# Linking of the split backward scans of the last conditioning job on VectorE, and a new division of the final pair-row sum between TensorE and VectorE

A Trainium2 kernel in raw Bass, reviewed for correctness before it was run.

## The reference

~~~python
import numpy as np
import jax
import jax.numpy as jnp
def _softmax(x, axis=-1):
    return jax.nn.softmax(x, axis=axis)
def _gelu(x):
    return jax.nn.gelu(x, approximate=True)
def _silu(x):
    return jax.nn.silu(x)
def _sigmoid(x):
    return jax.nn.sigmoid(x)
def _layernorm(x, axis=-1, eps=1e-05):
    m = jnp.mean(x, axis=axis, keepdims=True)
    v = jnp.var(x, axis=axis, keepdims=True)
    return (x - m) / jnp.sqrt(v + eps)
def _scatter_add(tgt, idx, src, axis=0):
    return tgt.at[idx].add(src)
def _segment_sum(src, seg, n):
    return jax.ops.segment_sum(src, seg, n)
kernel_name = 'mk_adaln_attn_ffn_d1_seqx_r8_65ba74'
def setup_inputs(seed: int=0):
    np.random.seed(seed)
    _w = jnp.asarray
    def _rec_inputs():
        import jax
        import jax.numpy as jnp
        _rk = jax.random.key(seed)
        x = -0.000125 + 0.9999 * jax.random.normal(jax.random.fold_in(_rk, 1), (4, 256, 256), jnp.float32)
        _lenS = 256 - jax.random.randint(jax.random.fold_in(_rk, 7), (4,), 0, max(1, 256 // 4) + 1, jnp.int32)
        _lenS2 = 256 - jax.random.randint(jax.random.fold_in(_rk, 8), (4,), 0, max(1, 256 // 4) + 1, jnp.int32)
        fside_BxSxS_0 = -1.52775e-05 + 0.999936 * jax.random.normal(jax.random.fold_in(_rk, 11), (4, 256, 256), jnp.float32)
        cond_512 = -5.03954e-05 + 1.00559 * jax.random.normal(jax.random.fold_in(_rk, 12), (4, 64), jnp.float32)
        return (x, fside_BxSxS_0, cond_512)
    x, fside_BxSxS_0, cond_512 = _rec_inputs()
    def _L0_cond_setup():
        import jax, jax.numpy as jnp
        from jax import lax
        import numpy as np
        B, T, C, TD = (8, 256, 256, 64)
        def _bi_wkv(r, k, v, w, u, time_emb):
            tf = jax.nn.sigmoid(jnp.sum(time_emb, axis=-1))[:, None, None]
            decay = jnp.exp(-jnp.exp(w.astype(jnp.float32)))[None, :] * (0.5 + 0.5 * tf[:, :, 0])
            kf = k.astype(jnp.float32)
            vf = v.astype(jnp.float32)
            ek = jnp.exp(jnp.minimum(kf, 30.0))
            ekv = ek * vf
            def step(carry, x):
                a, b = carry
                ekv_t, ek_t = x
                a = a * decay + ekv_t
                b = b * decay + ek_t
                return ((a, b), (a, b))
            ekv_t = jnp.swapaxes(ekv, 0, 1)
            ek_t = jnp.swapaxes(ek, 0, 1)
            init = (jnp.zeros_like(decay), jnp.zeros_like(decay))
            _, (nf, df) = lax.scan(step, init, (ekv_t, ek_t))
            _, (nb, db) = lax.scan(step, init, (ekv_t, ek_t), reverse=True)
            nf = jnp.swapaxes(nf, 0, 1)
            df = jnp.swapaxes(df, 0, 1)
            nb = jnp.swapaxes(nb, 0, 1)
            db = jnp.swapaxes(db, 0, 1)
            euk = jnp.exp(jnp.minimum(u.astype(jnp.float32)[None, None, :] + kf, 30.0))
            num = nf + nb - ekv + euk * vf
            den = df + db - ek + euk
            base = jax.nn.sigmoid(r.astype(jnp.float32)) * (num / jnp.maximum(den, 1e-08))
            out = base * (0.8 + 0.2 * tf)
            return out.astype(r.dtype)
        key = jax.random.key(seed)
        ks = jax.random.split(key, 6)
        return {'r': jax.random.normal(ks[0], (B, T, C), dtype=jnp.float32), 'k': jax.random.normal(ks[1], (B, T, C), dtype=jnp.float32), 'v': jax.random.normal(ks[2], (B, T, C), dtype=jnp.float32), 'w': jax.random.normal(ks[3], (C,), dtype=jnp.float32), 'u': jax.random.normal(ks[4], (C,), dtype=jnp.float32), 'time_emb': jax.random.normal(ks[5], (B, TD), dtype=jnp.float32)}
    _L0_cond_all = _L0_cond_setup()
    _L0_cond_in = {k: v for k, v in _L0_cond_all.items() if k in ('w', 'u')}
    del _L0_cond_all
    def _L0_attn_setup():
        import jax, jax.numpy as jnp
        import numpy as np
        H = 16
        HKV = 4
        HD = 128
        G = H // HKV
        key = jax.random.key(seed)
        ks = jax.random.split(key, 7)
        s = 0.02
        B, S, D = (2, 256, 256)
        return {'hidden_states': jax.random.normal(ks[0], (B, S, D), jnp.float32), 'Wq': jax.random.normal(ks[1], (D, H * HD), jnp.float32) * s, 'Wk': jax.random.normal(ks[2], (D, HKV * HD), jnp.float32) * s, 'Wv': jax.random.normal(ks[3], (D, HKV * HD), jnp.float32) * s, 'Wg': jax.random.normal(ks[4], (H * HD, HKV), jnp.float32) * s, 'Wd': jax.random.normal(ks[5], (HKV * HD, HKV), jnp.float32) * s, 'Wo': jax.random.normal(ks[6], (H * HD, D), jnp.float32) * s}
    _L0_attn_all = _L0_attn_setup()
    _L0_attn_in = {k: v for k, v in _L0_attn_all.items() if k in ('Wq', 'Wk', 'Wv', 'Wg', 'Wd', 'Wo')}
    del _L0_attn_all
    def _L0_cond2_setup():
        import jax, jax.numpy as jnp
        from jax import lax
        import numpy as np
        B, T, C, TD = (8, 256, 256, 64)
        def _bi_wkv(r, k, v, w, u, time_emb):
            tf = jax.nn.sigmoid(jnp.sum(time_emb, axis=-1))[:, None, None]
            decay = jnp.exp(-jnp.exp(w.astype(jnp.float32)))[None, :] * (0.5 + 0.5 * tf[:, :, 0])
            kf = k.astype(jnp.float32)
            vf = v.astype(jnp.float32)
            ek = jnp.exp(jnp.minimum(kf, 30.0))
            ekv = ek * vf
            def step(carry, x):
                a, b = carry
                ekv_t, ek_t = x
                a = a * decay + ekv_t
                b = b * decay + ek_t
                return ((a, b), (a, b))
            ekv_t = jnp.swapaxes(ekv, 0, 1)
            ek_t = jnp.swapaxes(ek, 0, 1)
            init = (jnp.zeros_like(decay), jnp.zeros_like(decay))
            _, (nf, df) = lax.scan(step, init, (ekv_t, ek_t))
            _, (nb, db) = lax.scan(step, init, (ekv_t, ek_t), reverse=True)
            nf = jnp.swapaxes(nf, 0, 1)
            df = jnp.swapaxes(df, 0, 1)
            nb = jnp.swapaxes(nb, 0, 1)
            db = jnp.swapaxes(db, 0, 1)
            euk = jnp.exp(jnp.minimum(u.astype(jnp.float32)[None, None, :] + kf, 30.0))
            num = nf + nb - ekv + euk * vf
            den = df + db - ek + euk
            base = jax.nn.sigmoid(r.astype(jnp.float32)) * (num / jnp.maximum(den, 1e-08))
            out = base * (0.8 + 0.2 * tf)
            return out.astype(r.dtype)
        key = jax.random.key(seed)
        ks = jax.random.split(key, 6)
        return {'r': jax.random.normal(ks[0], (B, T, C), dtype=jnp.float32), 'k': jax.random.normal(ks[1], (B, T, C), dtype=jnp.float32), 'v': jax.random.normal(ks[2], (B, T, C), dtype=jnp.float32), 'w': jax.random.normal(ks[3], (C,), dtype=jnp.float32), 'u': jax.random.normal(ks[4], (C,), dtype=jnp.float32), 'time_emb': jax.random.normal(ks[5], (B, TD), dtype=jnp.float32)}
    _L0_cond2_all = _L0_cond2_setup()
    _L0_cond2_in = {k: v for k, v in _L0_cond2_all.items() if k in ('w', 'u')}
    del _L0_cond2_all
    def _L0_ffn_setup():
        import jax, jax.numpy as jnp
        import numpy as np
        from jax import lax
        B, S, H = (2, 64, 256)
        I = 96
        E = 64
        K = 8
        key = jax.random.key(seed)
        k1, k2, k3, k4 = jax.random.split(key, 4)
        hidden_states = jax.random.normal(k1, (B, S, H), jnp.float32)
        gate_weight = jax.random.normal(k2, (E, H), jnp.float32) * 0.02
        gate_up_weights = jax.random.normal(k3, (E, H, 2 * I), jnp.float32) * 0.02
        down_weights = jax.random.normal(k4, (E, I, H), jnp.float32) * 0.02
        return {'hidden_states': hidden_states, 'gate_weight': gate_weight, 'gate_up_weights': gate_up_weights, 'down_weights': down_weights}
    _L0_ffn_all = _L0_ffn_setup()
    _L0_ffn_in = {k: v for k, v in _L0_ffn_all.items() if k in ('gate_weight', 'gate_up_weights', 'down_weights')}
    del _L0_ffn_all
    return {'x': x, 'fside_BxSxS_0': fside_BxSxS_0, 'cond_512': cond_512, 'L0_cond_w': _L0_cond_in['w'], 'L0_cond_u': _L0_cond_in['u'], 'L0_attn_Wq': _L0_attn_in['Wq'], 'L0_attn_Wk': _L0_attn_in['Wk'], 'L0_attn_Wv': _L0_attn_in['Wv'], 'L0_attn_Wg': _L0_attn_in['Wg'], 'L0_attn_Wd': _L0_attn_in['Wd'], 'L0_attn_Wo': _L0_attn_in['Wo'], 'L0_cond2_w': _L0_cond2_in['w'], 'L0_cond2_u': _L0_cond2_in['u'], 'L0_ffn_gate_weight': _L0_ffn_in['gate_weight'], 'L0_ffn_gate_up_weights': _L0_ffn_in['gate_up_weights'], 'L0_ffn_down_weights': _L0_ffn_in['down_weights']}
def reference(x, fside_BxSxS_0, cond_512, L0_cond_w, L0_cond_u, L0_attn_Wq, L0_attn_Wk, L0_attn_Wv, L0_attn_Wg, L0_attn_Wd, L0_attn_Wo, L0_cond2_w, L0_cond2_u, L0_ffn_gate_weight, L0_ffn_gate_up_weights, L0_ffn_down_weights):
    import jax
    import jax.numpy as jnp
    def _L0_cond_ref(r, k, v, w, u, time_emb):
        import jax, jax.numpy as jnp
        from jax import lax
        import numpy as np
        B, T, C, TD = (8, 256, 256, 64)
        def _bi_wkv(r, k, v, w, u, time_emb):
            tf = jax.nn.sigmoid(jnp.sum(time_emb, axis=-1))[:, None, None]
            decay = jnp.exp(-jnp.exp(w.astype(jnp.float32)))[None, :] * (0.5 + 0.5 * tf[:, :, 0])
            kf = k.astype(jnp.float32)
            vf = v.astype(jnp.float32)
            ek = jnp.exp(jnp.minimum(kf, 30.0))
            ekv = ek * vf
            def step(carry, x):
                a, b = carry
                ekv_t, ek_t = x
                a = a * decay + ekv_t
                b = b * decay + ek_t
                return ((a, b), (a, b))
            ekv_t = jnp.swapaxes(ekv, 0, 1)
            ek_t = jnp.swapaxes(ek, 0, 1)
            init = (jnp.zeros_like(decay), jnp.zeros_like(decay))
            _, (nf, df) = lax.scan(step, init, (ekv_t, ek_t))
            _, (nb, db) = lax.scan(step, init, (ekv_t, ek_t), reverse=True)
            nf = jnp.swapaxes(nf, 0, 1)
            df = jnp.swapaxes(df, 0, 1)
            nb = jnp.swapaxes(nb, 0, 1)
            db = jnp.swapaxes(db, 0, 1)
            euk = jnp.exp(jnp.minimum(u.astype(jnp.float32)[None, None, :] + kf, 30.0))
            num = nf + nb - ekv + euk * vf
            den = df + db - ek + euk
            base = jax.nn.sigmoid(r.astype(jnp.float32)) * (num / jnp.maximum(den, 1e-08))
            out = base * (0.8 + 0.2 * tf)
            return out.astype(r.dtype)
        return _bi_wkv(r, k, v, w, u, time_emb)
    def _L0_attn_ref(hidden_states, Wq, Wk, Wv, Wg, Wd, Wo):
        import jax, jax.numpy as jnp
        import numpy as np
        H = 16
        HKV = 4
        HD = 128
        G = H // HKV
        b, s, _ = hidden_states.shape
        scale = HD ** (-0.5)
        q_flat = hidden_states @ Wq
        k_flat = hidden_states @ Wk
        v_flat = hidden_states @ Wv
        gate = q_flat @ Wg
        delta = v_flat @ Wd
        bias = (jax.nn.sigmoid(gate) * delta).transpose(0, 2, 1)
        q = q_flat.reshape(b, s, HKV, G, HD).transpose(0, 2, 3, 1, 4)
        k = k_flat.reshape(b, s, HKV, HD).transpose(0, 2, 1, 3)
        v = v_flat.reshape(b, s, HKV, HD).transpose(0, 2, 1, 3)
        scores = jnp.einsum('bngqd,bnkd->bngqk', q, k) * scale
        logits = scores + bias[:, :, None, None, :]
        causal = jnp.tril(jnp.ones((s, s), dtype=bool))
        allowed = causal[None, None, None] & (bias > 0)[:, :, None, None, :]
        neg = jnp.finfo(logits.dtype).min
        logits = jnp.where(allowed, logits, neg)
        p = jax.nn.softmax(logits, axis=-1)
        o = jnp.einsum('bngqk,bnkd->bngqd', p, v)
        o = o.transpose(0, 3, 1, 2, 4).reshape(b, s, H * HD)
        return o @ Wo
    def _L0_cond2_ref(r, k, v, w, u, time_emb):
        import jax, jax.numpy as jnp
        from jax import lax
        import numpy as np
        B, T, C, TD = (8, 256, 256, 64)
        def _bi_wkv(r, k, v, w, u, time_emb):
            tf = jax.nn.sigmoid(jnp.sum(time_emb, axis=-1))[:, None, None]
            decay = jnp.exp(-jnp.exp(w.astype(jnp.float32)))[None, :] * (0.5 + 0.5 * tf[:, :, 0])
            kf = k.astype(jnp.float32)
            vf = v.astype(jnp.float32)
            ek = jnp.exp(jnp.minimum(kf, 30.0))
            ekv = ek * vf
            def step(carry, x):
                a, b = carry
                ekv_t, ek_t = x
                a = a * decay + ekv_t
                b = b * decay + ek_t
                return ((a, b), (a, b))
            ekv_t = jnp.swapaxes(ekv, 0, 1)
            ek_t = jnp.swapaxes(ek, 0, 1)
            init = (jnp.zeros_like(decay), jnp.zeros_like(decay))
            _, (nf, df) = lax.scan(step, init, (ekv_t, ek_t))
            _, (nb, db) = lax.scan(step, init, (ekv_t, ek_t), reverse=True)
            nf = jnp.swapaxes(nf, 0, 1)
            df = jnp.swapaxes(df, 0, 1)
            nb = jnp.swapaxes(nb, 0, 1)
            db = jnp.swapaxes(db, 0, 1)
            euk = jnp.exp(jnp.minimum(u.astype(jnp.float32)[None, None, :] + kf, 30.0))
            num = nf + nb - ekv + euk * vf
            den = df + db - ek + euk
            base = jax.nn.sigmoid(r.astype(jnp.float32)) * (num / jnp.maximum(den, 1e-08))
            out = base * (0.8 + 0.2 * tf)
            return out.astype(r.dtype)
        return _bi_wkv(r, k, v, w, u, time_emb)
    def _L0_ffn_ref(hidden_states, gate_weight, gate_up_weights, down_weights):
        import jax, jax.numpy as jnp
        import numpy as np
        from jax import lax
        B, S, H = (2, 64, 256)
        I = 96
        E = 64
        K = 8
        orig_shape = hidden_states.shape
        x = hidden_states.reshape(-1, H)
        T = x.shape[0]
        logits = x @ gate_weight.T
        probs = jax.nn.softmax(logits.astype(jnp.float32), axis=-1)
        routing_weights, selected_experts = lax.top_k(probs, K)
        wsum = routing_weights.sum(axis=-1, keepdims=True)
        wsum = jnp.where(wsum == 0, 1.0, wsum)
        routing_weights = (routing_weights / wsum).astype(x.dtype)
        combine = jnp.zeros((T, E), x.dtype).at[jnp.arange(T)[:, None], selected_experts].add(routing_weights)
        def body(acc, ws):
            wgu, wd, we = ws
            gu = x @ wgu
            gate, up = jnp.split(gu, 2, axis=-1)
            act = jax.nn.silu(gate) * up
            out = act @ wd
            return (acc + we[:, None] * out, None)
        init = jnp.zeros_like(x)
        final, _ = lax.scan(body, init, (gate_up_weights, down_weights, combine.T))
        return final.reshape(orig_shape)
    x = x + _L0_attn_ref(_L0_cond_ref(x, fside_BxSxS_0, fside_BxSxS_0, L0_cond_w, L0_cond_u, cond_512), L0_attn_Wq, L0_attn_Wk, L0_attn_Wv, L0_attn_Wg, L0_attn_Wd, L0_attn_Wo)
    x = x + _L0_ffn_ref(_L0_cond2_ref(x, fside_BxSxS_0, fside_BxSxS_0, L0_cond2_w, L0_cond2_u, cond_512), L0_ffn_gate_weight, L0_ffn_gate_up_weights, L0_ffn_down_weights)
    return x
_drawn_inputs = setup_inputs
def setup_inputs(seed=0):
    import zlib
    import numpy as np
    out = dict(_drawn_inputs(seed))
    spreads = {}
    factors = {'cond_512': 8.0,
     'L0_cond_u': 4.488,
     'L0_attn_Wq': 8.0,
     'L0_attn_Wk': 8.0,
     'L0_attn_Wg': 64.0,
     'L0_cond2_w': 8.0,
     'L0_cond2_u': 8.0,
     'L0_ffn_gate_weight': 8.0,
     'L0_ffn_gate_up_weights': 8.0,
     'L0_ffn_down_weights': 8.0}
    for name, (base, spread) in spreads.items():
        noise = np.random.default_rng([zlib.crc32(name.encode()), seed]).standard_normal(out[name].shape)
        drawn = base * np.exp(spread * noise) if base else spread * noise
        out[name] = jnp.asarray(drawn.astype(out[name].dtype))
    for name, factor in factors.items():
        out[name] = (out[name] * factor).astype(out[name].dtype)
    return out
~~~

## The kernel before

This version failed with a data race:

~~~text
RaceCondition: Single-core race (core 0)
READ(key_140) without proper synchronization with prior op WRITE(key_140) which is DVE instruction #626, but this READ is only synchronized with DVE instructions through #625.
Prior Instruction I-5115 : DVE TensorTensor wait:S[key_made]>=3 out=[dt.float32@key_140_set:[[128, 128], [1, 128]]] in=[dt.float32@key_140_set:[[128, 128], [1, 128]], dt.float32@picked_138_set:[[128, 128], [1, 128]]] op=AluOpType.mult  update:S[dve_seq]++1
Current Instruction I-5117 : DVE Max wait:S[dve_seq]>=118 out=[dt.float32@ktop_143_set+32:[[64, 128], [1, 8]]] in=[dt.float32@key_140_set:[[128, 128], [1, 64]]] 
~~~

Parts that the change does not touch are left out, as marked.

~~~python
from contextlib import ExitStack
import numpy as np
import concourse.bass as bass
from concourse import mybir
ALU = mybir.AluOpType
ACT = mybir.ActivationFunctionType
AX = mybir.AxisListType
F32 = mybir.dt.float32
F32R = mybir.dt.float32r
U32 = mybir.dt.uint32
I32 = mybir.dt.int32
SP_ENGINE = mybir.EngineType.SP
PE_ENGINE = mybir.EngineType.PE
ACT_ENGINE = mybir.EngineType.Activation
DVE_ENGINE = mybir.EngineType.DVE
P = 128
KIB = 1024
SLAB = 219 * KIB + 512
BIG = float(2.0 ** 100)
FLT_MIN = float(np.finfo(np.float32).tiny)
FLT_BIG = 3.0e38
EXP_CAP = 30.0
SIG_CAP = 88.0
BANK = 512
def adaln_attn_ffn(nc, x_t, side_t, cond, wu_t, wq_l, wk_l, wv_l, wq_t, wv_t, wgd_l, wo_l, gw_t, experts, out):
    _, NB, CC, T = side_t.shape
    C = CC * P
    NT = NB * T
    NTB = NT // P
    TB = T // P
    HD = P
    H = wq_l.shape[2] // HD
    KV = wk_l.shape[2] // HD
    G = H // KV
    NE = gw_t.shape[2]
    EW = experts.shape[2]
    I2 = (EW - C) // CC
    I = I2 // 2
    TD = cond.shape[1]
    TOPK = 8
    SCALE = float(HD) ** -0.5
    NU = NB * KV
    RW = C + 4
    CAP = NT
    HALF = NT // 2
    R = P // 2
    MORE = P
    NMORE = CAP // R - 1
    NROW = 10
    NCOPY = 4
    LOADS = 16
    PER = NE // LOADS
    NOUT = 6
    NPAIR = NT * TOPK
    assert C == 256 and T == 256 and G == 4 and NTB == 8 and TOPK == 8
    assert NE + (NT * TOPK - NE) // R <= NE + MORE and NE % (2 * LOADS) == 0
    bias_d = nc.dram_tensor("bias_rows", [NB, KV, T], F32, kind="Internal").ap()
    empty_d = nc.dram_tensor("empty_rows", [NB, KV, T], F32, kind="Internal").ap()
    slot_d = nc.dram_tensor("slot_rows", [NE * CAP, RW], F32, kind="Internal").ap()
    pair_d = nc.dram_tensor("pair_rows", [NPAIR, C], F32, kind="Internal").ap()
    with ExitStack() as ctx:
        slab_base = [0]
        slab = ctx.enter_context(nc.sbuf_tensor("slab", [P, SLAB // 4], F32))
# ... lines 64 to 66 left out
        def sem(name):
            return ctx.enter_context(nc.semaphore(name))
        ps = ctx.enter_context(nc.psum_tensor("ps", [P, 8, BANK], F32))
# ... lines 70 to 283 left out
        PARTS = 5
# ... lines 285 to 291 left out
        QUICK = NB - 2
# ... lines 293 to 302 left out
        LAST = (NTB - 2, NTB - 1)
        row_buf = lambda t: 2 if t == NTB - 1 else t % 2
        last_bank = (2, 5)
        HELD = NE - TOPK
        FIXED, EXTRA = NE // 2, MORE // 2
        SEQ = list(range(HELD // 2)) + list(range(FIXED, FIXED + EXTRA)) + list(range(HELD // 2, FIXED))
        NDBL = len(SEQ)
# ... lines 310 to 312 left out
        GROUPS = [[d] for d in range(TOPK // 2)] + [[d, d + 1] for d in range(TOPK // 2, NDBL, 2)]
        NG = len(GROUPS)
        group_of = {d: g for g, ds in enumerate(GROUPS) for d in ds}
        FIRST_EXTRA = SEQ.index(FIXED)
        LAST_EXTRA = FIRST_EXTRA + EXTRA - 1
        ROUNDS = [[g] for g in range(TOPK // 2)] + [[g, g + 1] for g in range(TOPK // 2, NG, 2)]
        NR = len(ROUNDS)
        TABLE_AT = 5
        IDLE = (5, 2, 3, 2)
        BY_ACT = (4, 6)
        AHEAD = 8
        late_two = free_scored + 7
        LATE_FROM, LATE_BEHIND, LATE_TWOS = 5, 9, (4, 3, 3)
# ... lines 326 to 333 left out
        HB = NTB // 2
        @block.sync
        def _(sp):
# ... lines 337 to 417 left out
            for r in range(TOPK):
# ... lines 419 to 423 left out
                for h in range(2):
                    sp.dma_start(pairs[r][:, h * HB:(h + 1) * HB],
                                 pair_d[k * NT:(k + 1) * NT].rearrange("(p b) c -> p b c", p=P)[:, h * HB:(h + 1) * HB]
                                 ).then_inc(pair_ld[r][h], 16)
            out_t = out.rearrange("b (j p) c -> p (b j) c", p=P)
            sp.wait_ge(y_ready, 1)
            sp.dma_start(out_t[:, 0:HB], x2tm[:, 0:HB]).then_inc(stored, 16)
            for i in range(2):
                sp.wait_ge(y_copied, i + 1)
                sp.dma_start(out_t[:, HB + 2 * i:HB + 2 * i + 2], pairs[0][:, HB + 2 * i:HB + 2 * i + 2]).then_inc(stored, 16)
            sp.wait_ge(stored, 48)
        @block.gpsimd
        def _(pool):
# ... lines 437 to 478 left out
            def send_rows(t, picks):
                r = rows[t % 2]
                for k in picks:
                    pool.wait_ge(rows_w, t * TOPK + k + 1)
                    nc.gpsimd.indirect_dma_start(
                        out=slot_d, out_offset=bass.IndirectOffsetOnAxis(ap=pair_slot[:, t, k:k + 1], axis=0),
                        in_=r[:, k, :], in_offset=None).then_inc(sent[t % 2], 16)
            def wq_low(n):
                pool.wait_ge(wq_hi, n + 1)
# ... lines 488 to 545 left out
            for j in range(TOPK):
                k = TOPK - 1 - j
                for i, t in enumerate(LAST):
                    pool.wait_ge(rows_x, t + 1)
                    pool.wait_ge(rows_w, TOPK * LAST[0] + 2 * j + i + 1)
                    nc.gpsimd.indirect_dma_start(
                        out=slot_d, out_offset=bass.IndirectOffsetOnAxis(ap=pair_slot[:, t, k:k + 1], axis=0),
                        in_=rows[row_buf(t)][:, k, :], in_offset=None).then_inc(last_sent[j], 16)
            for d in range(NDBL):
                pool.wait_ge(out_copied, group_of[d] + 1)
                if d >= NOUT:
                    pool.wait_ge(scattered[d % NOUT], 16 * (d // NOUT))
                nc.gpsimd.indirect_dma_start(
                    out=pair_d, out_offset=bass.IndirectOffsetOnAxis(ap=dest[:, d:d + 1], axis=0),
                    in_=out_rows(d), in_offset=None, bounds_check=NPAIR - 1, oob_is_err=False).then_inc(scattered[d % NOUT], 16)
        @block.scalar
        def _(act):
# ... lines 563 to 568 left out
            def proj_hi_part(j):
# ... lines 570 to 573 left out
                if kind == "Q":
                    p3 = p.rearrange("p (m t) -> p m t", m=2)
                    copy(qh[:, 2 * h:2 * h + 2, :], p3[:, :, P:T], -SCALE)
                    copy(qf[:, 2 * h:2 * h + 2, :], p3[:, :, 0:P], -SCALE).then_inc(proj_hi, 1)
                elif kind == "K":
                    if i:
                        act.wait_ge(scores, 3 * KV * i)
                    p3 = p.rearrange("p (m t) -> p m t", m=2)
                    copy(kf[:, 2 * h:2 * h + 2, :], p3[:, :, 0:P])
                    copy(kh[:, 2 * h:2 * h + 2, :], p3).then_inc(proj_hi, 1)
                elif kind == "V":
                    if h == 0:
                        copy(vf[i % 2][:, h, 0:BANK // 2], p[:, 0:BANK // 2]).then_inc(proj_hi, 1)
                    else:
                        copy(vf[i % 2][:, h, :], p)
                        copy(vh1[i % 2][:], p).then_inc(proj_hi, 1)
                elif kind == "G":
                    copy(gd[:], p[:, 0:TB * 2 * KV].rearrange("p (t e) -> p t e", t=TB)).then_inc(proj_hi, 1)
                    act.wait_ge(proj_lo, k + 1)
                    nc.scalar.activation(gs[:], ge[:], ACT.Exp).then_inc(gate_exp, 1)
                else:
                    if i > 0:
                        act.wait_ge(rows_stored, 32 * i)
                    copy(brow[:], p[0:8, 0:P]).then_inc(proj_hi, 1)
            def cond_exps(job):
                act.wait_ge(cond_in, job_no[job] + 1)
                nc.scalar.activation(ek[:], ek[:], ACT.Exp)
                nc.scalar.activation(euk[:], euk[:], ACT.Exp).then_inc(cond_exp, 1)
            def h_hi_part(b):
                act.wait_ge(h_full, b + 1)
                copy(hh[:, b % 2], hf[:, b % 2]).then_inc(h_hi, 1)
            def normalise(u, parts=slice(0, 2)):
                act.wait_ge(recips, u + 1)
                for lg, c in ((lg0, 0), (lg1, G))[parts]:
# ... lines 608 to 638 left out
            def fill_rows(t):
# ... lines 640 to 643 left out
                elif sent_ahead(t):
                    act.wait_ge(sent[t % 2], sent_ahead(t))
                copy(rows[row_buf(t)][:, :, 0:C], ps[:, turn_bank(t), 0:C].unsqueeze(1).to_broadcast([P, TOPK, C])).then_inc(rows_x, 1)
            act.wait_ge(tf_sum, 1)
            nc.scalar.activation(tf[:], tfsum[:], ACT.Sigmoid).then_inc(tf_ready, 1)
# ... lines 649 to 657 left out
            def wq_high(n):
                act.wait_ge(ld_wq, 16)
                w = slice(n * G * HD, (n + 1) * G * HD)
                copy(wqh[:, :, w], wq_raw[:, :, w]).then_inc(wq_hi, 1)
            act.wait_ge(gate_mix, 1)
            copy(gmix[:], ps[0:KV, 7, :].rearrange("p (s c) -> p s c", s=2)).then_inc(gmix_out, 1)
            act.wait_ge(gmix_turned, 1)
            copy(wgd[:].rearrange("p c (s n) -> p s c n", s=2),
# ... lines 666 to 681 left out
            for u in range(NU):
                n = u % KV
                early, late = round_parts(u)
                for i in range(3):
                    act.wait_ge(pt_done, 3 * u + i + 1)
                    copy(pt[i][:], ps[:, turned_bank[i], :]).then_inc(pt_copied, 1)
                    if u == NU - 1 and i == 0:
                        fill_rows(TB * QUICK + 1)
# ... lines 690 to 709 left out
                for i in range(2):
                    act.wait_ge(ot_done, 2 * u + i + 1)
                    copy(oT[:, :, i * P:(i + 1) * P], ps[:, 5 + i, :].rearrange("p (g q) -> p g q", g=G)).then_inc(ot_copied, 1)
                for j in projs[nq:] if n == 2 else []:
                    proj_hi_part(j)
# ... lines 715 to 722 left out
                for c, jb, part in late:
                    if part == 0 and (c, jb) == jobs[-1]:
                        cond_exps((c, jb))
                if u + 2 < NU:
# ... lines 727 to 729 left out
                for c, jb, part in late:
                    if part == 0 and (c, jb) != jobs[-1]:
                        cond_exps((c, jb))
                    if part == 4 and c == 0:
# ... lines 734 to 742 left out
            def copy_turned(a):
                n = len(GROUPS[a])
                act.wait_ge(at_done, a + 1)
                if a >= 2:
                    act.wait_ge(dn_done, a - 1)
                copy(aT[a % 2][0:I, 0:n, :], ps[0:I, 4 + a % 2, 0:n * P].rearrange("p (k t) -> p k t", k=n)).then_inc(at_copied, 1)
            def silu(u):
                n = len(GROUPS[u])
# ... lines 751 to 755 left out
            def copy_out(a):
# ... lines 757 to 762 left out
                if n == 1:
                    copy(out_rows(d), ps[:, 6 + a % 2, 0:C]).then_inc(out_copied, 1)
                else:
                    copy(eout[:, d % NOUT:d % NOUT + n, :], ps[:, 6 + a % 2, 0:n * C].rearrange("p (k c) -> p k c", k=n)
                         ).then_inc(out_copied, 1)
            def load_two(i):
# ... lines 769 to 772 left out
            def copy_down(g):
                for d in GROUPS[g]:
# ... lines 775 to 783 left out
                    if m % AHEAD == 0:
                        _, o8 = nc.values_load_multi_w_load_instructions(
                            t_off[0:1, 1, m:m + AHEAD], engines=[ACT_ENGINE], min_val=0, max_val=(NE - 1) * EW,
                            skip_runtime_bounds_check_because="each is 0 or an expert's number times the width of its weights")
                        for k in range(AHEAD):
                            dn_off[m + k] = o8[k]
                    if m >= NCOPY:
                        act.wait_ge(dn_done, group_of[FIRST_EXTRA + m - NCOPY] + 1)
                    copy(copy_dn[m % NCOPY][0:I], wts[0:I, bass.ds(dn_off[m] + CC * I2, C)]).then_inc(dn_copied, 1)
            for k in range(NTB // 2):
                act.wait_ge(x2_turned, k + 1)
                copy(x2tm[:, 2 * k:2 * k + 2, :], ps[:, 6 + k % 2, :].rearrange("p (t c) -> p t c", t=2)).then_inc(x2_copied, 1)
            def load_own_rows(d):
                for h in range(2):
                    first = (2 * SEQ[d] + h) * CAP
                    nc.scalar.dma_start(xrow[d][h * R:(h + 1) * R], slot_d[first:first + R, :]).then_inc(rows_ld[d], 16)
            next_two = late_two
            for g in range(NR + 2):
                if g == 3:
                    act.wait_ge(last_sent[TOPK - 2], 16 * len(LAST))
                    act.wait_ge(last_sent[TOPK - 1], 16 * len(LAST))
                    act.wait_ge(x2_turned, NTB // 2)
                    for d in BY_ACT:
                        load_own_rows(d)
                us = ROUNDS[g - 1] if 1 <= g <= NR else []
                outs = ROUNDS[g - 2] if g >= 2 else []
                if g == LATE_FROM:
                    act.wait_ge(rows_ld[LATE_BEHIND], 32)
                if LATE_FROM <= g < LATE_FROM + len(LATE_TWOS):
                    for i in range(next_two, next_two + LATE_TWOS[g - LATE_FROM]):
                        load_two(i)
                    next_two += LATE_TWOS[g - LATE_FROM]
                for a in outs:
                    copy_turned(a)
                for u in us:
                    silu(u)
                for a in outs:
                    copy_out(a)
                for u in us:
                    copy_down(u)
            for i in range(2):
                act.wait_ge(pe_folded, i + 1)
                copy(pairs[0][:, HB + 2 * i:HB + 2 * i + 2], ps[:, i, :].rearrange("p (b c) -> p b c", b=2)).then_inc(y_copied, 1)
        @block.vector
        def _(dve):
            seq = [0]
            def link(ins):
                seq[0] += 1
                ins.then_inc(dve_seq, 1)
                dve.wait_ge(dve_seq, seq[0])
            V = nc.vector
            f32 = lambda a: a.bitcast(F32)
            def cond_part(c, b, part):
                n = job_no[(c, b)]
                v = vT[:, :, b * T:(b + 1) * T]
                d = lambda cc: decay[:, c, cc, b:b + 1]
                if part == 0:
                    dve.wait_ge(ld_side[b], 16)
                    V.tensor_scalar(ek[:], v, EXP_CAP, None, ALU.min)
                    for cc in range(CC):
                        ucol = wu[:, 4 * c + 2 + cc:4 * c + 3 + cc]
                        ins = V.tensor_scalar(euk[:, cc, :], v[:, cc, :], ucol, EXP_CAP, ALU.add, ALU.min)
                    ins.then_inc(cond_in, 1)
                elif part == 1:
                    dve.wait_ge(cond_exp, n + 1)
                    link(V.tensor_tensor(ekv[:], ek[:], v, ALU.mult))
                    for cc in range(CC):
# ... lines 851 to 853 left out
                    link(ins)
                elif part == 2:
                    for cc in range(CC):
                        ins = scan_back(c, b, cc)
                    join_scans(c, b, ins)
                elif part == 3:
                    dve.wait_ge(cond_sum, 2 * n + 1)
                    link(V.tensor_scalar(df[:], df[:], 1e-8, None, ALU.max))
                    link(V.reciprocal(df[:], df[:]))
                else:
                    dve.wait_ge(cond_sum, 2 * (n + 1))
                    if c == 0:
                        link(V.scalar_tensor_tensor(out=nf[:], in0=nf[:], scalar=ofac[:, b:b + 1], in1=df[:], op0=ALU.mult, op1=ALU.mult))
                        dve.wait_ge(sig_ready, b + 1)
                        V.tensor_tensor(hf[:, b % 2], nf[:], sig[:, :, b * T:(b + 1) * T], ALU.mult).then_inc(h_full, 1)
                    else:
                        link(V.scalar_tensor_tensor(out=sig[:, :, b * T:(b + 1) * T], in0=nf[:], scalar=ofac[:, b:b + 1], in1=df[:], op0=ALU.mult, op1=ALU.mult))
            def rev(a):
                return a[:, ::-1]
            def scan_back(c, b, cc):
                dd = decay[:, c, cc, b:b + 1].to_broadcast([P, T])
                V.tensor_tensor_scan(out=rev(nb_[:, cc, 0:T]), data0=dd, data1=rev(ekv[:, cc, :]), initial=0.0, op0=ALU.mult, op1=ALU.add)
                return V.tensor_tensor_scan(out=rev(db_[:, cc, 0:T]), data0=dd, data1=rev(ek[:, cc, :]), initial=0.0, op0=ALU.mult, op1=ALU.add)
            def join_scans(c, b, scanned):
                link(scanned)
                for cc in range(CC):
                    dd = decay[:, c, cc, b:b + 1]
                    V.scalar_tensor_tensor(out=nf[:, cc, :], in0=nb_[:, cc, 1:T + 1], scalar=dd, in1=nf[:, cc, :], op0=ALU.mult, op1=ALU.add)
                    ins = V.scalar_tensor_tensor(out=df[:, cc, :], in0=db_[:, cc, 1:T + 1], scalar=dd, in1=df[:, cc, :], op0=ALU.mult, op1=ALU.add)
                ins.then_inc(cond_scan, 1)
            def h_lo_part(b):
                dve.wait_ge(h_hi, b + 1)
                V.tensor_tensor(hl[:, b % 2], hf[:, b % 2], f32(hh[:, b % 2]), ALU.subtract).then_inc(h_lo, 1)
            def proj_lo_part(j):
                kind, i, h = j
                k = order[j]
                dve.wait_ge(proj_hi, k + 1)
                p = ps[:, k % 2, :]
                if kind == "Q":
                    s_ = slice(2 * h, 2 * h + 2)
                    V.scalar_tensor_tensor(out=ql[:, s_, :], in0=p.rearrange("p (m t) -> p m t", m=2)[:, :, P:T], scalar=-SCALE,
                                           in1=f32(qh[:, s_, :]), op0=ALU.mult, op1=ALU.subtract).then_inc(proj_lo, 1)
                elif kind == "K":
                    s_ = slice(2 * h, 2 * h + 2)
                    V.tensor_tensor(kl[:, s_, :], p.rearrange("p (m t) -> p m t", m=2), f32(kh[:, s_, :]),
                                    ALU.subtract).then_inc(proj_lo, 1)
                elif kind == "V":
                    if h == 0:
                        V.tensor_copy(vf[i % 2][:, h, BANK // 2:BANK], p[:, BANK // 2:BANK]).then_inc(proj_lo, 1)
                    else:
                        V.tensor_tensor(vl1[i % 2][:], p, f32(vh1[i % 2][:]), ALU.subtract).then_inc(proj_lo, 1)
                elif kind == "G":
                    V.tensor_scalar(ge[:], gd[:, :, 0:KV], -1.0, SIG_CAP, ALU.mult, ALU.min).then_inc(proj_lo, 1)
                    dve.wait_ge(gate_exp, i + 1)
                    link(V.tensor_scalar(gs[:], gs[:], 1.0, None, ALU.add))
                    link(V.reciprocal(gs[:], gs[:]))
                    link(V.scalar_tensor_tensor(out=gs[:], in0=gs[:], scalar=FLT_MIN, in1=gs[:], op0=ALU.is_ge, op1=ALU.mult))
# ... lines 911 to 942 left out
            def route_h(b):
                dve.wait_ge(sig2_ready, b + 1)
                s_ = slice(b * T, (b + 1) * T)
                V.tensor_tensor(vT[:, :, s_], vT[:, :, s_], sig[:, :, s_], ALU.mult).then_inc(h2_full, 1)
            def route_shift(b):
# ... lines 948 to 950 left out
            def route_pick(b):
# ... lines 952 to 958 left out
                link(ins)
                link(V.tensor_scalar(picked[:], rrep[:], 0.0, None, ALU.is_lt))
                for t in range(TB):
                    n = TB * b + t
# ... lines 963 to 974 left out
            def route_slots(b):
                for t in range(TB):
                    ins = V.max(ktop[:, TB * b + t, :], key[:, t, :])
                link(ins)
                hs = slice(TB * b, TB * (b + 1))
                link(V.tensor_scalar(pair_slot[:, hs], ktop[:, hs], -1.0, None, ALU.add))
            def route_rows(n):
                t = n % TB
# ... lines 983 to 1000 left out
            for c in range(2):
                for cc in range(CC):
                    ins = V.tensor_scalar(decay[:, c, cc, :], dfac[:], edec[:, c, cc:cc + 1], None, ALU.mult)
            link(ins)
            cond_part(0, 0, 1)
            scan_back(0, 0, 0)
            link(scan_back(0, 0, 1))
            for acc, scanned in ((df, db_), (nf, nb_)):
                for cc in range(CC):
                    ins = V.scalar_tensor_tensor(out=acc[:, cc, :], in0=scanned[:, cc, 1:T + 1], scalar=decay[:, 0, cc, 0:1],
                                                 in1=acc[:, cc, :], op0=ALU.mult, op1=ALU.add)
            link(ins)
            link(V.tensor_tensor(df[:], df[:], euk[:], ALU.add))
            V.tensor_scalar(df[:], df[:], 1e-8, None, ALU.max).then_inc(cond_scan, 1)
            dve.wait_ge(cond_scan, 1)
            link(V.reciprocal(df[:], df[:]))
# ... lines 1017 to 1026 left out
            make_logits(0)
            scan_back(0, 1, 0)
            for j in first_projs[8:]:
                proj_lo_part(j)
            row_sums(0)
            join_scans(0, 1, scan_back(0, 1, 1))
            make_logits(1)
            cond_part(0, 1, 3)
            cond_part(0, 1, 4)
            for u in range(NU):
# ... lines 1037 to 1040 left out
                for part in early:
                    if part == (*jobs[-1], 1):
                        cond_part(*part)
                if 0 < u < NU - 2:
# ... lines 1045 to 1049 left out
                nq = 0 if u + 2 >= NU else 2
                for j in projs[:2]:
                    proj_lo_part(j)
                for c in routed_slow(u, 1):
                    route_shift(c)
                for c in routed_quick(u, 1):
                    route_pick(c)
                for part in early:
                    if part != (*jobs[-1], 1):
                        cond_part(*part)
                if u == 0:
                    row_sums(1)
                for j in projs[2:nq]:
                    proj_lo_part(j)
                for c in routed_slow(u, 2):
                    route_key(c)
                for j in projs[nq:]:
                    proj_lo_part(j)
                if u + 2 < NU:
                    make_logits(u + 2)
                for c in routed_quick(u, 0):
                    route_h(c)
                if u == NU - 3:
                    for cc in range(CC):
                        scanned = scan_back(*jobs[-1], cc)
                for c in routed_quick(u + 1, 2):
                    route_key(c)
                    route_slots(c)
                if u == NU - 3:
                    row_sums(u + 2)
                for c in routed_quick(u + 1, 2):
                    for t in sent_in(u):
                        route_rows(t)
                if u == NU - 3:
                    join_scans(*jobs[-1], scanned)
                for part in late:
                    if part != (*jobs[-1], 2):
                        cond_part(*part)
                if u == NU - 1:
                    dve.wait_ge(out_done, NB)
                    xs = xT[:, :, b * T:(b + 1) * T]
                    link(V.tensor_tensor(xs, ps[:, 7, :].rearrange("p (m t) -> p m t", m=CC), xs, ALU.add))
                elif n == KV - 1:
                    dve.wait_ge(out_done, b + 1)
                    xs = xT[:, :, b * T:(b + 1) * T]
                    V.tensor_tensor(xs, ps[:, 7, :].rearrange("p (m t) -> p m t", m=CC), xs, ALU.add).then_inc(x_added, 1)
                if u == 0:
                    h_lo_part(1)
                for c, jb, part in early + late:
                    if part == 4 and c == 0:
                        h_lo_part(jb)
                if u + 2 < NU:
                    for c in routed_slow(u, 2):
                        route_slots(c)
                    for t in sent_in(u):
                        if not quick_block(t):
                            route_rows(t)
                for c in routed_slow(u, 1):
                    route_pick(c)
                for c in routed_slow(u, 0):
                    route_h(c)
            last_ps = lambda i: ps[:, last_bank[i], 0:NE]
            last_cols = lambda i: slice(LAST[i] * P, (LAST[i] + 1) * P)
            def add_block(i):
                dve.wait_ge(out_done, NB + i + 1)
# ... lines 1115 to 1120 left out
            def shift_block(i):
                dve.wait_ge(rt_logits, NB + i)
                link(V.tensor_reduce(rmx[:, i:i + 1], last_ps(i), AX.X, ALU.max))
                V.tensor_scalar(rl[:, i, :], last_ps(i), rmx[:, i:i + 1], None, ALU.subtract).then_inc(rt_shift, 1)
            def slots_block(i):
                dve.wait_ge(pos_done, NB + i)
# ... lines 1127 to 1130 left out
                link(V.max(ktop[:, LAST[i], :], key[:, i, :]))
                link(V.tensor_scalar(pair_slot[:, LAST[i], :], ktop[:, LAST[i], :], -1.0, None, ALU.add))
            def last_hit(m):
                j, i = divmod(m, len(LAST))
# ... lines 1135 to 1160 left out
            flat = lambda a: a.rearrange("p e i -> p (e i)")
            part = lambda h: slice(h * R, (h + 1) * R)
            for h in range(2):
                ins = V.tensor_scalar(valid[part(h), 0:FIXED], ps[part(h), 0, h:NE:2], row_in[part(h), 0:1], None, ALU.is_gt)
            link(ins)
            link(V.tensor_scalar(to_dump[:, 0:FIXED], valid[:, 0:FIXED], 1.0, dump_p[:, 0:1], ALU.is_lt, ALU.mult))
# ... lines 1167 to 1169 left out
            def tile_table(step):
                if step == 0:
                    V.tensor_scalar(t_num[:], t_left[:], float(R), None, ALU.min)
                    link(V.tensor_scalar(t_has[:], t_left[:], 0.0, None, ALU.is_gt))
                elif step == 1:
                    V.tensor_tensor_scan(out=flat(t_left[:]), data0=ones[:, 0:1].to_broadcast([P, NE * NMORE]), data1=flat(t_has[:]),
# ... lines 1176 to 1184 left out
                else:
# ... lines 1186 to 1188 left out
                    for h in range(2):
                        ins = V.tensor_scalar(valid[part(h), FIXED:FIXED + EXTRA], ps[part(h), 5, P + h:2 * P:2], row_back[part(h), 0:1],
                                              None, ALU.is_gt)
                    link(ins)
                    V.tensor_scalar(to_dump[:, FIXED:FIXED + EXTRA], valid[:, FIXED:FIXED + EXTRA], 1.0, dump_p[:, 0:1], ALU.is_lt,
# ... lines 1194 to 1218 left out
            def copy_gate_up(g):
                for d in GROUPS[g]:
# ... lines 1221 to 1227 left out
                    if m % AHEAD == 0:
                        _, o8 = nc.values_load_multi_w_load_instructions(
                            t_off[0:1, 1, m:m + AHEAD], engines=[DVE_ENGINE], min_val=0, max_val=(NE - 1) * EW,
                            skip_runtime_bounds_check_because="each is 0 or an expert's number times the width of its weights")
                        for k in range(AHEAD):
                            gu_off[m + k] = o8[k]
# ... lines 1234 to 1240 left out
                    find_rows(x)
                us = ROUNDS[g - 1] if g else []
                for k in range(max(len(us), len(ins_))):
                    if k < len(us):
                        dve.wait_ge(dest_ready, us[k] + 1)
                        weigh(us[k])
                    if k < len(ins_):
                        copy_gate_up(ins_[k])
                if g == TABLE_AT:
                    tile_table(5)
                if g == 0:
                    tile_table(0)
                    tile_table(1)
                elif g == 1:
                    tile_table(2)
                    tile_table(3)
                elif g == 2:
                    tile_table(4)
            for r in range(TOPK):
                dve.wait_ge(pair_ld[r][0], pair_landing)
                ins = V.tensor_tensor(x2tm[:, 0:HB], x2tm[:, 0:HB], pairs[r][:, 0:HB], ALU.add)
                if r + 1 < TOPK:
                    link(ins)
            ins.then_inc(y_ready, 1)
        @block.tensor
        def _(pe):
            def mm3(o_, a, b_, start, stop):
                nc.tensor.matmul(o_, a[0], b_[0], start=start, stop=False)
                nc.tensor.matmul(o_, a[0], b_[1], start=False, stop=False)
                return nc.tensor.matmul(o_, a[1], b_[0], start=False, stop=stop)
            T_ = lambda o_, i_, n=P: nc.tensor.transpose(o_, i_, ident[0:n, 0:n])
            pe.wait_ge(ld_wgd, 16)
            for m in range(H):
                if m % G == 0:
                    pe.wait_ge(ld_wtq[m // G], 16)
                nc.tensor.matmul(ps[0:KV, 7, 0:C], wgd_sb[:, m, :], wT[:, m, :], start=(m == 0), stop=(m == H - 1))
            pe.wait_ge(ld_wvt, 16)
            for m in range(KV):
                ins = nc.tensor.matmul(ps[0:KV, 7, C:2 * C], wgd_sb[:, H + m, :], wvT[:, m, :], start=(m == 0), stop=(m == KV - 1))
            ins.then_inc(gate_mix, 1)
            pe.wait_ge(ident_ready, 2)
            pe.wait_ge(gmix_out, 1)
            for j in range(2 * CC):
                ins = T_(ps[:, 6, j * KV:(j + 1) * KV], gmix[:, j // CC, j % CC * P:(j % CC + 1) * P], KV)
            ins.then_inc(gmix_turned, 1)
            def proj(j):
                kind, i, h = j
                k = order[j]
                b = i // KV if kind == "Q" else i
# ... lines 1290 to 1317 left out
                else:
# ... lines 1319 to 1321 left out
                    for m in range(2):
                        head = (i % KV) * G + 2 * h + m
                        for cc in range(CC):
                            s_ = slice(head * HD, (head + 1) * HD)
                            ins = mm3(p[:, m * T:(m + 1) * T], (wqh[:, cc, s_], wql[:, cc, s_]), (hh[:, b % 2, cc, :], hl[:, b % 2, cc, :]),
                                      cc == 0, cc == CC - 1)
# ... lines 1328 to 1363 left out
            def weigh_values(u):
                b, n = divmod(u, KV)
                hd = slice(n * HD, (n + 1) * HD)
                vals, rest = vf[b % 2], (vh1[b % 2], vl1[b % 2])
                pe.wait_ge(pt_copied, 3 * u + 1)
# ... lines 1369 to 1515 left out
            def gate_up(u):
                for d in GROUPS[u]:
# ... lines 1518 to 1522 left out
                    if 0 <= m and m % AHEAD == 0:
                        _, o8 = nc.values_load_multi_w_load_instructions(
                            t_off[0:1, 0, m:m + AHEAD], engines=[PE_ENGINE], min_val=0, max_val=(NE - 1) * EW,
                            skip_runtime_bounds_check_because="each is 0 or an expert's number times the width of its weights")
                        for k in range(AHEAD):
                            off_of[m + k] = o8[k]
# ... lines 1529 to 1567 left out
                        ins = nc.tensor.matmul(ps[h * R:(h + 1) * R, 6 + a % 2, k * C:(k + 1) * C], aT[a % 2][0:I, k, h * R:(h + 1) * R], moving,
                                               start=True, stop=True)
                ins.then_inc(dn_done, 1)
            def keep_clock(n):
                for _ in range(n):
                    nc.tensor.matmul(ps[:, 5, :], ident[:], x2tm[:, 0:2, :].rearrange("p t c -> p (t c)"), start=True, stop=True)
            for g in range(NR + 2):
                outs = ROUNDS[g - 2] if g >= 2 else []
                if g < len(IDLE):
                    keep_clock(IDLE[g])
                for x in ROUNDS[g] if g < NR else []:
                    turn_rows(x)
                for a in outs:
                    turn_act(a)
                for u in ROUNDS[g - 1] if 1 <= g <= NR else []:
                    gate_up(u)
                for a in outs:
                    down(a)
                if g == TABLE_AT:
                    pe.wait_ge(cols_ready, 1)
                    pe.wait_ge(at_copied, g - 1)
                    for k in range(3):
                        ins = T_(ps[:, 5, k * P:(k + 1) * P], t_cols[:, k:k + 1].to_broadcast([P, P]))
                    ins.then_inc(cols_turned, 1)
            for r in range(-1, TOPK):
                if r >= 0:
                    pe.wait_ge(pair_ld[r][1], pair_landing)
                for i in range(2):
                    terms = x2tm if r < 0 else pairs[r]
                    ins = nc.tensor.matmul(ps[:, i, :], ident[:], terms[:, HB + 2 * i:HB + 2 * i + 2].rearrange("p b c -> p (b c)"),
                                           start=(r < 0), stop=(r == TOPK - 1))
                    if r == TOPK - 1:
                        ins.then_inc(pe_folded, 1)
_INS = ['x_t', 'side_t', 'cond_512', 'wu_t', 'wq_l', 'wk_l', 'wv_l', 'wq_t', 'wv_t', 'wgd_l', 'wo_l', 'gw_t', 'experts']
_OUTS = [((4, 256, 256), 'float32')]
def laid_out(np_, inputs):
    by_row = lambda a: np_.ascontiguousarray(np_.reshape(a, (a.shape[0] // P, P, a.shape[1])).transpose(1, 0, 2))
    turned = lambda a: np_.ascontiguousarray(np_.transpose(a, (0, 2, 1)).reshape(a.shape[0], -1, P, a.shape[1]).transpose(2, 0, 1, 3))
    vecs = [inputs["L0_cond_w"], inputs["L0_cond_u"], inputs["L0_cond2_w"], inputs["L0_cond2_u"]]
    return {
        "x_t": by_row(np_.reshape(inputs["x"], (-1, inputs["x"].shape[2])).T),
        "side_t": turned(inputs["fside_BxSxS_0"]),
        "wu_t": np_.ascontiguousarray(np_.stack([np_.reshape(v, (-1, P)) for v in vecs]).reshape(-1, P).T),
        "wq_l": by_row(inputs["L0_attn_Wq"]),
        "wk_l": by_row(inputs["L0_attn_Wk"]),
        "wv_l": by_row(inputs["L0_attn_Wv"]),
        "wq_t": by_row(inputs["L0_attn_Wq"].T),
        "wv_t": by_row(inputs["L0_attn_Wv"].T),
        "wgd_l": by_row(np_.concatenate([inputs["L0_attn_Wg"], inputs["L0_attn_Wd"]])),
        "wo_l": by_row(inputs["L0_attn_Wo"]),
        "gw_t": by_row(inputs["L0_ffn_gate_weight"].T),
    }
def kernel(**inputs):
    import numpy as _np
    import concourse.bacc as _bacc
    from concourse import mybir as _mybir
# ... lines 1624 to 1633 left out
    for name in _INS:
        a = _np.ascontiguousarray(inputs[name])
        arrays[f"in_{name}_dram"] = a
        args.append(nc.dram_tensor(f"in_{name}_dram", a.shape, _mybir.dt.from_np(a.dtype), kind="ExternalInput").ap())
    for i, (shape, dtype) in enumerate(_OUTS):
        dt = _mybir.dt.from_np(_np.dtype(dtype))
        args.append(nc.dram_tensor(f"out_{i}_dram", shape, dt, kind="ExternalOutput").ap())
# ... lines 1641 to 1644 left out
~~~

## The change

The backward scans of the last conditioning job are issued early so that routing work can sit between them and the join. They are now linked into VectorE's own sequence semaphore where they are issued, and the join is told that no further link is needed. At the tail, TensorE folds the second half of the tokens over the residual and the first seven pair buffers in PSUM. VectorE then adds the eighth pair buffer while it evacuates PSUM, which replaces that buffer's fold matmul plus a ScalarE copy.

~~~diff
--- before.py
+++ after.py
@@ -820,11 +820,8 @@
                 for a in outs:
                     copy_out(a)
                 for u in us:
                     copy_down(u)
-            for i in range(2):
-                act.wait_ge(pe_folded, i + 1)
-                copy(pairs[0][:, HB + 2 * i:HB + 2 * i + 2], ps[:, i, :].rearrange("p (b c) -> p b c", b=2)).then_inc(y_copied, 1)
         @block.vector
         def _(dve):
             seq = [0]
             def link(ins):
@@ -874,9 +871,10 @@
                 dd = decay[:, c, cc, b:b + 1].to_broadcast([P, T])
                 V.tensor_tensor_scan(out=rev(nb_[:, cc, 0:T]), data0=dd, data1=rev(ekv[:, cc, :]), initial=0.0, op0=ALU.mult, op1=ALU.add)
                 return V.tensor_tensor_scan(out=rev(db_[:, cc, 0:T]), data0=dd, data1=rev(ek[:, cc, :]), initial=0.0, op0=ALU.mult, op1=ALU.add)
             def join_scans(c, b, scanned):
-                link(scanned)
+                if scanned is not None:
+                    link(scanned)
                 for cc in range(CC):
                     dd = decay[:, c, cc, b:b + 1]
                     V.scalar_tensor_tensor(out=nf[:, cc, :], in0=nb_[:, cc, 1:T + 1], scalar=dd, in1=nf[:, cc, :], op0=ALU.mult, op1=ALU.add)
                     ins = V.scalar_tensor_tensor(out=df[:, cc, :], in0=db_[:, cc, 1:T + 1], scalar=dd, in1=df[:, cc, :], op0=ALU.mult, op1=ALU.add)
@@ -1070,9 +1068,10 @@
                 for c in routed_quick(u, 0):
                     route_h(c)
                 if u == NU - 3:
                     for cc in range(CC):
-                        scanned = scan_back(*jobs[-1], cc)
+                        ins = scan_back(*jobs[-1], cc)
+                    link(ins)
                 for c in routed_quick(u + 1, 2):
                     route_key(c)
                     route_slots(c)
                 if u == NU - 3:
@@ -1080,9 +1079,9 @@
                 for c in routed_quick(u + 1, 2):
                     for t in sent_in(u):
                         route_rows(t)
                 if u == NU - 3:
-                    join_scans(*jobs[-1], scanned)
+                    join_scans(*jobs[-1], None)
                 for part in late:
                     if part != (*jobs[-1], 2):
                         cond_part(*part)
                 if u == NU - 1:
@@ -1261,8 +1260,14 @@
                 ins = V.tensor_tensor(x2tm[:, 0:HB], x2tm[:, 0:HB], pairs[r][:, 0:HB], ALU.add)
                 if r + 1 < TOPK:
                     link(ins)
             ins.then_inc(y_ready, 1)
+            dve.wait_ge(pair_ld[TOPK - 1][1], pair_landing)
+            for i in range(2):
+                dve.wait_ge(pe_folded, i + 1)
+                blocks = slice(HB + 2 * i, HB + 2 * i + 2)
+                V.tensor_tensor(pairs[0][:, blocks], ps[:, i, :].rearrange("p (b c) -> p b c", b=2), pairs[TOPK - 1][:, blocks],
+                                ALU.add).then_inc(y_copied, 1)
         @block.tensor
         def _(pe):
             def mm3(o_, a, b_, start, stop):
                 nc.tensor.matmul(o_, a[0], b_[0], start=start, stop=False)
@@ -1588,16 +1593,16 @@
                     pe.wait_ge(at_copied, g - 1)
                     for k in range(3):
                         ins = T_(ps[:, 5, k * P:(k + 1) * P], t_cols[:, k:k + 1].to_broadcast([P, P]))
                     ins.then_inc(cols_turned, 1)
-            for r in range(-1, TOPK):
+            for r in range(-1, TOPK - 1):
                 if r >= 0:
                     pe.wait_ge(pair_ld[r][1], pair_landing)
                 for i in range(2):
                     terms = x2tm if r < 0 else pairs[r]
                     ins = nc.tensor.matmul(ps[:, i, :], ident[:], terms[:, HB + 2 * i:HB + 2 * i + 2].rearrange("p b c -> p (b c)"),
-                                           start=(r < 0), stop=(r == TOPK - 1))
-                    if r == TOPK - 1:
+                                           start=(r < 0), stop=(r == TOPK - 2))
+                    if r == TOPK - 2:
                         ins.then_inc(pe_folded, 1)
 _INS = ['x_t', 'side_t', 'cond_512', 'wu_t', 'wq_l', 'wk_l', 'wv_l', 'wq_t', 'wv_t', 'wgd_l', 'wo_l', 'gw_t', 'experts']
 _OUTS = [((4, 256, 256), 'float32')]
 def laid_out(np_, inputs):
~~~

## The check

The check is the build for the chip, then a run in the instruction-level simulator with its race detector on. The run must end, and the outputs must be finite and agree with the reference within bounds. The ways it can end:

A. it passes
B. a data race: two accesses to the same memory (SBUF, PSUM or DRAM) that nothing orders, a PSUM bank conflict among them
C. a semaphore race: a wait that different increments can meet, or an increment or clear that is not ordered with a wait and can change what the wait sees
D. deadlock or hang: instructions wait on each other for ever, whether the build finds the cycle, the simulator stops, or the run times out
E. NaN or inf turns up in an output or on the way
F. wrong values: finite, but they differ from the reference by more than the check allows
G. a read of memory that was never written or still holds another tile's data, or an access out of bounds
H. the build refuses the kernel: no space, an operand or instruction that the hardware rules do not allow, or a check of the builder such as low-precision accumulation
I. the chip stops the program with an error

## The review, before the run

**The reported race.** `link` does two things: it attaches an increment to `ins`, and it emits a wait for `seq[0]` at the current point of the stream. The old code held `scanned` back and linked it only in `join_scans`. Its increment therefore sat on an instruction that runs before the `route_key` and `route_slots` links, while its number was taken after them.

The message fits this. With 117 links before it, the scan raises `dve_seq` to 118. The key multiply (#626) is numbered 118 but in fact raises the count to 119, so `wait >=118` is already met by the scan's increment. The Max then reads `key` unordered.

Now `link(ins)` follows the four scans directly. The scan takes 118 and is awaited at 118; the key multiply takes 119 and is awaited at 119. Number order and execution order agree again.

**The join.** `join_scans(*jobs[-1], None)` skips the link, and its reads of `nb_` and `db_` come after the scan wait on the same engine. The linked instruction is the last scan of `cc = 1`, so the earlier three are covered by engine order. `nf` and `df` come from part 1, which ends in its own `link`. The routing and row-sum code in between has no visible write to these buffers.

**Other uses of the delayed pattern.** `cond_part` part 2 links straight after its scans. `join_scans(0, 1, scan_back(0, 1, 1))` evaluates the scan and links it at once. The prologue uses `link(scan_back(0, 0, 1))`. No other visible instruction is linked after a later link has been numbered.

**PE fold.** `range(-1, TOPK - 1)` gives r = -1..6. `start` is on -1, and `stop` and `pe_folded` are on 6. Banks 0 and 1 each get eight matmuls of 512 fp32 columns, exactly one bank. `pe_folded` rises twice, and VectorE waits for 1 and then 2. While VectorE reads bank 0, PE may still write bank 1, which is a different bank.

**VectorE add.** The operands are `ps[:, i, :]` viewed as [128, 2, 256] and `pairs[7]` of the same shape. Only one input is in PSUM, which the PSUM page of the Trainium skill requires, and both are fp32. `dve.wait_ge(pair_ld[TOPK - 1][1], pair_landing)` orders the read of `pairs[7]` after its load. It uses the threshold that PE used for the same semaphore family.

**Overwriting `pairs[0]`.** The output covers blocks 4–7 of `pairs[0]`. PE read them at r = 0, before either r = 6 matmul. PE also waited for `pair_ld[0][1]` first, so `pe_folded` carries the order with the DMA as well. VectorE's own reads of `pairs[0]` covered blocks 0–3 only.

**Output.** `y_copied` now gets both increments from VectorE and none from ScalarE; SP waits for 1 and 2. `stored` reaches 16 + 32 = 48. `y_ready` is raised before the new waits, so the first output DMA is not held up, and nothing that PE or the loads need depends on the new VectorE instructions. There is no cycle.

**Values.** The second half is x2 plus pairs 0..6 on PE plus pair 7 on VectorE: each term once. Only the rounding order changes.

**Reuse of banks 0 and 1.** The r = -1 matmuls have no explicit wait. They follow the last `down`, whose inputs pass through the ScalarE and VectorE work on the last groups. That part is unchanged but partly hidden.

**Least trusted place.** The previous run stopped just after VectorE instruction #626, in trip u = 13. Everything after it in this arrangement has not been exercised: `row_sums(15)` between routing steps, the expert rounds and the tail. An older ordering fault there, in hidden lines, would now surface. The visible waits show none.

Chances: A 0.75, B 0.11, C 0.03, D 0.04, E 0.01, F 0.03, G 0.01, H 0.02, I 0.00.

Forecast: A

## The result

The version passed the check.

## Why

**Number and increment agree again.** `link` puts `ins.then_inc(dve_seq, 1)` on an instruction already emitted and takes `seq[0]`, with its wait, at the place of the call. In the failed version the last scan was emitted before `route_key`, but `join_scans` linked it after `route_slots`. Its increment therefore rose early under a late number.

Only the code between the scans and the join, inside `if u == NU - 3:` trips, saw a count one ahead. Before the scan and after the join, numbers and increments agreed. NU = 4 × 4 = 16, so this is u = 13.

The tool text fits. The Max waits for `S[dve_seq]>=118` and is covered only through #625, while #626 writes `key` and carries its own `++1`. Counting the scan's early increment, #626 takes the count to 119, not 118. Which instruction #625 is, is not shown, since `route_key` is left out.

**The join still has its order.** `link(ins)` after the `cc` loop waits on the last of four scans. The message speaks of being synchronized "through #625", so a wait on a later VectorE instruction covers earlier ones. `join_scans(*jobs[-1], None)` can then read `nb_` and `db_`. Linking `scanned` only in the join, as before, would have brought the early increment back.

**Load of the eighth buffer.** PE no longer waits for `pair_ld[7][1]`, and VectorE's earlier loop waits only for `pair_ld[r][0]`. The new `dve.wait_ge(pair_ld[TOPK - 1][1], pair_landing)` alone orders this DMA before the add. Without it the read of `pairs[7]`, blocks 4–7, would be unordered (not run).

**Fold counts.** `range(-1, TOPK - 1)` runs r = -1 to 6: eight matmuls per bank, with `start` at -1 and `stop` and the increment at `r == TOPK - 2`. `pe_folded` reaches 2 and VectorE waits for 1, then 2. Had the increment stayed at `TOPK - 1`, it would never fire, and VectorE and then SP would wait for ever. Had the range, `stop` and the increment all stayed as before beside the new add, pair 7 would count twice (neither run).

**Overwriting `pairs[0]`.** PE reads blocks 4–7 at r = 0, after its load, and raises `pe_folded` only at r = 6. VectorE's earlier adds read blocks 0–3. The output overlaps no unfinished reader.

**PSUM.** VectorE reads bank 0 while PE may still write bank 1. The add has one PSUM input, the other being `pairs[TOPK - 1]`.

**Output.** The ScalarE copies are gone, so `y_copied` gets exactly two increments, both from VectorE. SP waits for 1 and 2, and `stored` reaches 48.

**What stays open.** The two edits were run together, so the runs do not separate them. The failed run stopped at the routing, so the old tail is not known to pass or fail. The first use of banks 0 and 1 at r = -1 rests partly on lines left out; the pass shows it held in the simulator. No timing is shown, so a gain in speed is not settled.

## On a chip

No chip run is shown. The simulator pass leaves open the real engine timing around banks 0 and 1, where the Trainium skill's PSUM page says a same-bank collision raises an error and can spoil data, and the exact rounding of the fp32 sums now divided between TensorE and VectorE. In the code, `pe_folded` and the separate banks guard the first point.

## The review in hindsight

The forecast was right. The deciding step was to read `link` as two acts at two places: "Its increment therefore sat on an instruction that runs before the `route_key` and `route_slots` links, while its number was taken after them." That explained the tool text and showed why linking at the scans cures it. The tail was then closed by counts: r = -1..6, two increments of `pe_folded`, two of `y_copied`, 48 for `stored`.

Two statements were firmer than their support. "With 117 links before it, the scan raises `dve_seq` to 118" assumes that nothing is linked between the scan and #626, in lines that are left out. "VectorE instruction #626, in trip u = 13" was given without the argument, which the code does supply: the count runs ahead only between the scans and the join, and both stand under `u == NU - 3`.

Neither changed the outcome. The chance kept for an ordering fault after the old stopping point was reasonable, since no earlier run shown had gone past it.

## What to carry to other kernels

Where a helper both attaches a semaphore increment and takes the next number, call it in the order in which the instructions are emitted. An increment attached late to an earlier instruction lets every numbered wait in between pass one increment early.
When work moves from one engine to another, list the waits that went with the old place, such as the load of an operand, and find each on the new engine. Then recount the increments of every semaphore against its waits.
